# A change to a kernel

A Trainium2 kernel in raw Bass. Each change is traced through the code before it is run; then its result is given, and at the end why.

## The inputs

The reference program's inputs, by name, type and shape:

~~~text
x: float32 [8, 100, 512]
ctx_1024: float32 [8, 722, 512]
L0_xattn_w_q: float32 [512, 512]
L0_xattn_w_k: float32 [512, 512]
L0_xattn_w_v: float32 [512, 512]
L0_xattn_w_o: float32 [512, 512]
L0_ffn_gate_w: float32 [8, 512]
L0_ffn_balance_bias: float32 [8]
L0_ffn_w1: float32 [8, 1024, 512]
L0_ffn_w2: float32 [8, 512, 1024]
L1_xattn_Wq: float32 [512, 512]
L1_xattn_bq: float32 [512]
L1_xattn_Wk: float32 [512, 512]
L1_xattn_bk: float32 [512]
L1_xattn_Wv: float32 [512, 512]
L1_xattn_bv: float32 [512]
L1_xattn_Wo: float32 [512, 512]
L1_xattn_bo: float32 [512]
L1_ffn_Wg: float32 [8, 512]
L1_ffn_ln_scale: float32 [8, 512]
L1_ffn_ln_bias: float32 [8, 512]
L1_ffn_W1: float32 [8, 512, 128]
L1_ffn_b1: float32 [8, 128]
L1_ffn_W2: float32 [8, 128, 512]
L1_ffn_b2: float32 [8, 512]
~~~

## The kernel

This version passes the check below. Parts that the changes do not touch are left out, as marked.

~~~python
from contextlib import ExitStack
import concourse.bass as bass
import numpy as np
from concourse import mybir
NB, TQ, D = 8, 100, 512
NT = NB * TQ
NK = 722
NH, DH = 16, 32
NE = 8
HID0 = 1024
HID1 = 128
P = 128
C = D // P
HALF_K = NK // 2
# ... lines 15 to 21 left out
LN_EPS = 1e-5
def key_rows(t):
    return LAST_K if t == KT_TILES - 1 else P
UNITS = [("K", 0, 0), ("K", 0, 1), ("V", 0), ("V", 1), ("K", 1, 0), ("V", 2), ("K", 1, 1),
         ("K", 2, 0), ("V", 3), ("K", 2, 1), ("V", 4), ("K", 3, 0), ("V", 5), ("K", 3, 1)]
NU = len(UNITS)
V_FIRST = UNITS.index(("V", 0))
STEPS = NH + 2
K_UNIT = {(u[1], u[2]): n for n, u in enumerate(UNITS) if u[0] == "K"}
PAIR_LAST = [K_UNIT[(1, 1)], K_UNIT[(3, 1)]]
def pass_steps():
    width = [D if u[0] == "V" else HALF_K for u in UNITS]
    total, done = 3 * C * sum(width), 0
    steps = [[] for _ in range(NH)]
    for u in range(NU):
# ... lines 37 to 43 stand in the diff
for pair in range(2):
    assert PAIR_LAST[pair] in sum(ENDS_AT[8 * pair + 7:], [])
assert max(map(len, ENDS_AT)) <= 2
def build(nc, a):
    fp32, fp16, u32 = mybir.dt.float32, mybir.dt.float16, mybir.dt.uint32
    ALU = mybir.AluOpType
    ACT = mybir.ActivationFunctionType
    AX = mybir.AxisListType
    ctx = ExitStack()
    with ctx:
# ... lines 54 to 58 left out
        tok = sb("tok", [P, NB, D])
        xT = sb("xT", [P, 2, C, NT], fp16)
        xTf = sb("xTf", [P, C, NT])
        yT = xTf
        QT = xTf[:, :, :].rearrange("p c t -> p (c t)").bitcast(fp16).rearrange(
            "p (s c t) -> p s c t", s=2, c=C)
        W = sb("W", [P, 4, 2, C, D], fp16)
        ident = sb("ident", [P, P])
        ident16 = sb("ident16", [P, P], fp16)
# ... lines 68 to 71 left out
        padB = sb("padB", [P, 2, D], fp16)
        ones = sb("ones", [P, 2], fp16)
# ... lines 74 to 78 left out
        mv = sb("mv", [P, NB, 2])
        ve = sb("ve", [P, NB])
        mhalf = sb("mhalf", [P, 1])
        rstd = sb("rstd", [P, NB])
        red = sb("red", [P, NH // 2, DH])
        rowsum = sb("rowsum", [P, 2, NH])
        rrec = sb("rrec", [P, NH // 2])
        negmax = sb("negmax", [P, 2])
        AREA = 28144
        arena = sb("arena", [P, AREA])
# ... lines 89 to 94 left out
        ctxH = [part(C * NK, fp16).rearrange("p (s c n) -> p s c n", s=2, c=C) for _ in range(2)]
        KT = part(C * NK, fp16).rearrange("p (s g n) -> p s g n", s=2, g=C)
        kst_at = at[0]
        Kst = part(NH * NK // 2, fp16).rearrange("p (h n) -> p h n", h=NH)
        V = [part(KT_TILES * NH * DH, fp16).rearrange("p (t h s d) -> p t h s d", t=KT_TILES, h=NH, s=2)
             for _ in range(2)]
        qst_at = at[0]
        Qst = [part(NH * TQ // 2, fp16).rearrange("p (h q) -> p h q", h=NH) for _ in range(2)]
        pr_at = at[0]
        Pr = [part(KT_TILES * P) for _ in range(2)]
        PT = [part(KT_TILES * P, fp16).rearrange("p (s t q) -> p s t q", s=2, t=KT_TILES) for _ in range(2)]
# ... lines 106 to 111 left out
        boB = arena[:, pr_at:pr_at + D]
        at[0] = 0
        wf = part(C * HID0)
        w1 = part(C * HID0, fp16).rearrange("p (s c n) -> p s c n", s=2, c=C)
        hs = [part(HALF_T) for _ in range(4)]
        hp = hs[2:]
        hc = part(HT * NT, fp16).rearrange("p (s j t) -> p s j t", s=2, j=HT)
        comb = part(NE * NT).rearrange("p (e t) -> p e t", e=NE)
        w2 = part(C * HID0, fp16).rearrange("p (s j n) -> p s j n", s=2, j=HT)
# ... lines 121 to 128 left out
        g_c = part(NB * NE).rearrange("p (b e) -> p b e", b=NB)
        g_h = part(NB * NE, fp16).rearrange("p (s b e) -> p s b e", s=2, b=NB)
        g_n = part(NB)
        assert at[0] <= AREA
        wf1 = wf.rearrange("p (c n) -> p c n", c=C)
        wfe = wf.rearrange("p (c e n) -> p c e n", c=C, e=NE)
        w1e = w1[:, :, :, :].rearrange("p s c (e n) -> p s c e n", e=NE)
        Wflat = W[:, :, :, :, :].rearrange("p w s c n -> p (w s c n)")
# ... lines 137 to 144 stand in the diff
        LOGITS_OUT = (15, 20)
        SPREAD_BANKS = (O_BANK + 1, J_BANK + 1)
        x_in, ident_in, small_in, bias_in = sem("x_in"), sem("ident_in"), sem("small_in"), sem("bias_in")
        bo_in, bo_add, const_set, bias_split = sem("bo_in"), sem("bo_add"), sem("const_set"), sem("bias_split")
        pad_set, id16_set, lns_scaled = sem("pad_set"), sem("id16_set"), sem("lns_scaled")
        w_in = [sem(f"w_in{k}") for k in range(4)]
        w_hi, w_split, w_scaled = sem("w_hi"), sem("w_split"), sem("w_scaled")
        ln_st, ln_ag, ln_var, ln_rs, ln_out = sem("ln_st"), sem("ln_ag"), sem("ln_var"), sem("ln_rs"), sem("ln_out")
# ... lines 153 to 157 left out
        ctx_in, ctx_begun, ctx_hi, ctx_split = sem("ctx_in"), sem("ctx_begun"), sem("ctx_hi"), sem("ctx_split")
# ... lines 159 to 170 left out
        yt_ps, x_new = sem("yt_ps"), sem("x_new")
# ... lines 172 to 179 left out
        APPLY_AT = {2 * k + 6: k for k in range(6)}
        LNT_AT = {2 * k + 7: k for k in range(6)}
        def weight_chunks_at(s, layer, b):
            if b == NB - 2 and 4 <= s < 8:
                return [(layer, 3, s - 4)]
            if b == NB - 2 and layer == 0 and 8 <= s < 12:
                return [(1, 2, s - 8)]
            if b == NB - 1 and layer == 0 and 3 <= s < 11:
# ... lines 188 to 195 stand in the diff
                     {3: range(0, 3), 4: range(3, 5), 5: range(5, 8), 6: range(8, 11), 7: range(11, 13),
                      8: range(13, 16)})
        POOL_NORMS = 5
        POOL_CHUNKS = C // 2
        def expert_blocks_at(s, layer, b):
            if layer == 1 and b == NB - 1 and 3 <= s < 11:
                return [(n // NE, n % NE) for n in range(4 * (s - 3), 4 * (s - 2))]
            return []
# ... lines 204 to 206 left out
        def head(gb, par, h):
            return (gb, par, h) if h >= 0 else (gb - 1, 1 - par, h + NH)
        block = ctx.enter_context(nc.Block())
        @block.sync
        def _(sp):
# ... lines 212 to 218 left out
            def stack_q(b, par):
                for r in range(3):
                    for j in range(4):
                        src = QT[32 * j:32 * j + 32, r // 2, :, bass.ds(b * TQ, TQ)]
                        sp.dma_start(Qst[par][32 * r:32 * r + 32, j:NH:4, :], src).then_inc(qst_in[par], 16)
            def stack_k(gb, pair):
                sp.wait_ge(proj_lo, gb * NU + PAIR_LAST[pair] + 1)
# ... lines 226 to 236 left out
            sp.dma_start(biasF[0:1, 0, :], a["bq"]).then_inc(bias_in, 16)
            sp.dma_start(biasF[0:1, 1, :], a["bk"]).then_inc(bias_in, 16)
            sp.dma_start(biasF[32:33, 0, :], a["bq"]).then_inc(bias_in, 16)
            sp.dma_start(biasF[32:33, 1, :], a["bk"]).then_inc(bias_in, 16)
# ... lines 241 to 248 left out
            for layer in range(2):
# ... lines 250 to 255 left out
                if layer == 1:
                    sp.wait_ge(y_ps, 2 * C * NE)
                    sp.dma_start(boB[0:TQ, :], a["bo"].partition_broadcast(TQ)).then_inc(bo_in, 16)
# ... lines 259 to 276 left out
                if layer == 0:
                    sp.wait_ge(proj_ps, (NB - 1) * NU)
                    load_weights(1, 2)
                def next_weights():
# ... lines 281 to 283 left out
                    else:
                        sp.wait_ge(proj_ps, (g0 + NB - 1) * NU)
                        sp.dma_start(wf, a["w1_1"]).then_inc(wf_in, 16)
                next_stacks(NB - 2, g0 + NB - 2, 0, next_weights)
                sp.wait_ge(proj_ps, (g0 + NB) * NU)
# ... lines 289 to 308 left out
            for b in range(NB):
                sp.wait_ge(x_new, NB + b + 1)
# ... lines 311 to 313 left out
        def _(pool):
            def split_ctx(gb, par):
                pool.wait_ge(ctx_in, 16 * (gb + 1))
                pool.sem_inc(ctx_begun, 1)
                nc.gpsimd.tensor_copy(ctxH[par][:, 0, :, :], ctxF[:, :, :]).then_inc(ctx_hi, 1)
                pool.wait_ge(ctx_hi, gb)
                nc.gpsimd.tensor_tensor(ctxH[par][:, 1, :, :], ctxF[:, :, :], ctxH[par][:, 0, :, :], ALU.subtract)\
                    .then_inc(ctx_split, 1)
            def norm_root(n, b):
# ... lines 323 to 332 stand in the diff
                                        ALU.subtract, ALU.mult).then_inc(ln_out, 1)
            def rescale(weights):
                nc.gpsimd.tensor_scalar(weights, weights, W_SCALE, None, ALU.mult).then_inc(w_scaled, 1)
            def weight_scale(layer, k, c):
                pool.wait_ge(w_in[k], 16 * (layer + 1))
                rescale(Wf[layer][k][:, c, :])
            def w1_scale(k):
# ... lines 340 to 344 left out
                    .then_inc(w_split, 1)
            def w1_low(k):
                pool.wait_ge(fw_hi, k + 1)
                nc.gpsimd.tensor_tensor(w1[:, 1, k, :], wf1[:, k, :], w1[:, 0, k, :], ALU.subtract).then_inc(w1_begun, 1)
            pool.wait_ge(const_set, 1)
            for layer in range(2):
                g0 = layer * NB
# ... lines 352 to 358 stand in the diff
                        gb = g0 + 2 * i + par
                        pool.wait_ge(proj_ps, (gb + 1) * NU)
                        split_ctx(gb + 2, par)
                for s in range(STEPS):
# ... lines 363 to 374 stand in the diff
                        if layer == 1 and MOMENTS_AT[s] < POOL_NORMS:
                            norm_apply(3, MOMENTS_AT[s])
                norm_root(2 * layer + 1, NB - 1)
                if layer == 0:
                    pool.wait_ge(g_ps, 1)
                    nc.gpsimd.memset(yT[:, :, :], 0.0).then_inc(y_add, 2)
        @block.tensor
        def _(pe):
            mm = nc.tensor.matmul
            def bank(k, rows, cols):
                return psum[0:rows, k, 0:cols]
            def rows_transpose(k, b, done):
                for c in range(C):
                    last = nc.tensor.transpose(psum[:, k, c * TQ:(c + 1) * TQ],
                                               tok[0:TQ, b, c * P:(c + 1) * P], ident[0:TQ, 0:TQ])
                last.then_inc(done, 1)
            def three(out, lhs, rhs, first=True, last=True, passes=range(3)):
                n = len(lhs)
                for c in range(n):
                    for k in passes:
                        l_, r_ = lhs[c][k == 2], rhs[c][k == 1]
                        ins = mm(out, l_, r_, start=first and c == 0 and k == 0,
                                 stop=last and c == n - 1 and k == 2)
# ... lines 398 to 400 left out
            def queries(layer, us):
                for u in us:
# ... lines 403 to 409 left out
                    if layer == 1:
                        mm(out, padB[:, 0, g * P:(g + 1) * P], ones[:, 0:1].broadcast_to([P, HALF_T]),
                           start=True, stop=False)
                    cols = slice(g * P, (g + 1) * P)
                    three(out, [(W[:, 2, 0, c, cols], W[:, 2, 1, c, cols]) for c in range(C)],
                          [xT_of(c, slice(half * HALF_T, (half + 1) * HALF_T)) for c in range(C)],
                          first=layer == 0).then_inc(q_ps, 1)
            def project(layer, gb, par, u, c, passes=range(3), static_first=False):
                begins = c == 0 and passes[0] == 0
                if begins:
# ... lines 420 to 426 left out
                    else:
                        pe.wait_ge(proj_lo, gb * NU + u - 1)
# ... lines 429 to 431 left out
                ends = dict(first=c == 0, last=c == C - 1, passes=passes)
                if UNITS[u][0] == "K":
                    _, g, half = UNITS[u]
                    out = bank(k, P, HALF_K)
                    if layer == 1 and begins:
                        mm(out, padB[:, 1, g * P:(g + 1) * P], ones[:, 0:1].broadcast_to([P, HALF_K]),
# ... lines 438 to 440 left out
                    cols = slice(g * P, (g + 1) * P)
# ... lines 442 to 452 left out
            def score(gb, par, h, first):
                if h % 8 == 0:
                    pe.wait_ge(kst_in[h // 8], 192 * (gb + 1))
                if h > 0 or not first:
                    pe.wait_ge(probs, gb * NH + h)
                for half in range(2):
                    last = mm(psum[0:TQ, S_BANK + half, 0:HALF_K], Qst[par][0:96, h, :],
                              Kst[0:96, h, half * HALF_K:(half + 1) * HALF_K], start=True, stop=True)
                last.then_inc(scores, 1)
            def probs_transpose(gb, h, first):
                pe.wait_ge(probs, gb * NH + h + 1)
                for k in range(2):
                    if h > 0 or not first:
                        pe.wait_ge(pt_lo, 2 * (gb * NH + h) + k - 1)
                    for t in range(3):
                        last = nc.tensor.transpose(psum[:, T_BANK + k, t * TQ:(t + 1) * TQ],
                                                   Pr[h % 2][0:TQ, (3 * k + t) * P:(3 * k + t + 1) * P],
                                                   ident[0:TQ, 0:TQ])
                    last.then_inc(probsT, 1)
            def values(gb, par, h):
                if h == 0:
                    pe.wait_ge(proj_lo, (gb + 1) * NU)
                pe.wait_ge(pt_lo, 2 * (gb * NH + h + 1))
                half, k = h // 8, h % 8
                for t in range(KT_TILES):
                    r = key_rows(t)
                    for s in range(2):
                        last = mm(psum[:, O_BANK + half, k * 2 * DH:(k + 1) * 2 * DH],
# ... lines 481 to 483 left out
                last.then_inc(pv, 1)
            def output_transpose(layer, k):
# ... lines 486 to 489 left out
                elif k == 0:
                    pe.wait_ge(proj_lo, NB * (layer + 1) * NU)
# ... lines 492 to 498 left out
            def output_product(layer, k, half):
# ... lines 500 to 506 left out
                ins = three(bank(J_BANK + 1, TQ, D), [xT_of(c, slice(k * TQ, (k + 1) * TQ)) for c in cs],
                            [(W[:, 3, 0, c, :], W[:, 3, 1, c, :]) for c in cs], first=half == 0, last=half == 1)
# ... lines 509 to 519 left out
            def attend(layer, gb, par, first=False, more=True):
                pe.wait_ge(qst_in[par], (gb - par) * 96 + 192)
                for s in range(NH if more else STEPS):
                    if s < NH:
                        score(gb, par, s, first)
                    if (s > 0 or not first) and s <= NH:
# ... lines 526 to 539 left out
                    if not more and s >= NH:
                        for b in (2 * (s - NH), 2 * (s - NH) + 1):
                            gate(layer, b)
            def gate(layer, b):
# ... lines 544 to 550 left out
                for c in range(C):
                    last = mm(psum[0:TQ, O_BANK, b * NE:(b + 1) * NE], xTf[:, c, b * TQ:(b + 1) * TQ],
                              gateT[:, layer, c, :], start=c == 0, stop=c == C - 1)
                if b == NB - 1 or layer == 1 and b == NB // 2 - 1:
                    last.then_inc(g_ps, 1)
            def hidden_biases(e0):
# ... lines 557 to 559 left out
                for e in (e0, e0 + 1):
                    for c in range(C):
                        last = mm(hidden_bias[:, e:e + 1], wf1[:, c, e * P:(e + 1) * P],
                                  lnbT[:, c, e:e + 1], start=c == 0, stop=c == C - 1)
                if e0 == NE - 2:
                    last.then_inc(bh_ps, 1)
            def spread_gates(layer, ns):
                splits = 2 if layer == 0 else 1
                for n in ns:
# ... lines 569 to 576 left out
                    for k in range(4):
                        b = 4 * half + k
                        for s in range(splits):
                            last = mm(psum[:, SPREAD_BANKS[n % 2], k * TQ:(k + 1) * TQ],
                                      g_h[0:TQ, s, b, e:e + 1].broadcast_to([TQ, P]), ident16[0:TQ, 0:TQ],
                                      start=s == 0, stop=s == splits - 1)
                    last.then_inc(comb_ps, 1)
            def mask_rows():
                pe.wait_ge(bh_out, 1)
                pe.wait_ge(ts_lo, 4 * NB)
                for half in range(2):
                    for k in range(4):
                        last = mm(psum[0:NE, O_BANK + 2 * half, k * TQ:(k + 1) * TQ], g_c[0:TQ, 4 * half + k, :],
                                  ident[0:TQ, 0:TQ], start=True, stop=True)
                    last.then_inc(mask_ps, 1)
            def expert(xe, first, layer, between):
                pe.wait_ge(fw_split, 2 * xe + 1)
                for n in range(2 * HT):
# ... lines 595 to 599 left out
                    cols = slice(j * P, (j + 1) * P)
                    three(bank(n % 4, P, HALF_T), [(w1[:, 0, c, cols], w1[:, 1, c, cols]) for c in range(C)],
                          [xT_of(c, slice(half * HALF_T, (half + 1) * HALF_T)) for c in range(C)]).then_inc(h_ps, 1)
# ... lines 603 to 605 left out
                for u in range(2 * C):
# ... lines 607 to 610 left out
                    cols = slice(half * HALF_T, (half + 1) * HALF_T)
# ... lines 612 to 614 left out
                    for j in range(HT):
                        if m == 0:
                            pe.wait_ge(h_lo, xe * 2 * HT + half * HT + j + 1)
                        ins = three(out, [(w2[:, 0, j, m * P:(m + 1) * P], w2[:, 1, j, m * P:(m + 1) * P])],
                                    [tuple(hc[:, s, j, cols] for s in range(2))],
                                    first=j == 0 and layer == 0, last=j == HT - 1)
# ... lines 621 to 623 left out
            def y_rows(layer, b):
# ... lines 625 to 628 left out
                if b >= 2:
                    pe.wait_ge(x_new, NB * layer + b - 1)
                for c in range(C):
                    last = nc.tensor.transpose(psum[0:TQ, T_BANK + b % 2, c * P:(c + 1) * P],
                                               yT[:, c, b * TQ:(b + 1) * TQ], ident[:, :])
                last.then_inc(yt_ps, 1)
            pe.wait_ge(const_set, 1)
            for layer in range(2):
                g0 = layer * NB
                def units(us):
                    for u in us:
                        for c in range(C):
                            project(layer, g0, 0, u, c, static_first=True)
                def norm_rows(b):
                    if b >= 2:
                        pe.wait_ge(ts_lo, NB * 2 * layer + b - 1)
                    elif layer == 1:
                        pe.wait_ge(x_new, 7 + b)
                    pe.wait_ge(ln_out, NB * 2 * layer + b + 1)
                    rows_transpose(T_BANK + b % 2, b, ts_ps)
                units(range(0, 2))
                for u, bs in ((2, range(0, 4)), (3, range(4, 6)), (4, range(6, 8))):
                    if layer == 1:
# ... lines 652 to 665 stand in the diff
                    attend(layer, g0 + 2 * i + 1, 1)
                    attend(layer, g0 + 2 * i + 2, 0)
                attend(layer, g0 + NB - 3, 1)
                attend(layer, g0 + NB - 2, 0)
                attend(layer, g0 + NB - 1, 1, more=False)
                def last_rows():
                    output_transpose(layer, NB - 1)
                def last_product():
                    norm_transpose(layer, NB - 2)
                    output_product(layer, NB - 1, 0)
                    output_product(layer, NB - 1, 1)
                    for b in range(4, NB - 1):
                        gate(layer, b)
                def last_norm():
# ... lines 680 to 686 stand in the diff
                    expert(0, True, 0, {**tail, **spread})
                    with pe.Fori(1, NE) as e:
                        expert(e, False, 0, {})
                else:
                    def before_output():
                        pe.wait_ge(comb_out, 32)
                        pe.wait_ge(mask_out, 2)
                        pe.wait_ge(b2_split, 1)
                    expert(NE, True, 1, {
                        **tail, ("h", 3): [last_gate, lambda: spread_gates(1, SPREAD_AT[1][3])],
# ... lines 697 to 702 left out
        def _(act):
# ... lines 704 to 732 left out
            def unit_high(gb, par, u, very_first=False):
                act.wait_ge(proj_ps, gb * NU + u + 1)
# ... lines 735 to 740 left out
                else:
                    t = UNITS[u][1]
                    r = key_rows(t)
                    out, src = V[par][0:r, t, :, 0, :], psum[0:r, k, :].rearrange("p (h d) -> p h d", h=NH)
                nc.scalar.activation(out, src, copy, scale=UNSCALE).then_inc(proj_hi, 1)
            def probabilities(gb, par, h):
                act.wait_ge(maxed, gb * NH + h + 1)
# ... lines 748 to 751 left out
            def probsT_high(gb, h, first):
                if h >= 2 or not first:
                    act.wait_ge(pv, gb * NH + h - 1)
                for k in range(2):
                    act.wait_ge(probsT, 2 * (gb * NH + h) + k + 1)
# ... lines 757 to 759 left out
            def attend(layer, b, gb, par, first=False, more=True):
                last_batch = not more
                for s in range(NH if more else STEPS + 1):
                    if s == 0 and not first:
                        for u in ENDS_AT[NH - 1]:
# ... lines 765 to 772 left out
                    if (s > 0 or not first) and s <= NH:
                        probsT_high(*head(gb, par, s - 1)[::2], first)
                    if s < NH:
                        probabilities(gb, par, s)
                    for lay, k, c in weight_chunks_at(s, layer, b):
                        if last_batch:
                            n = 4 * k + c
                            act.wait_ge(w_scaled, n + 1)
                        weight_high(lay, k, c, 1.0 if last_batch else W_SCALE)
                    for c, e in expert_blocks_at(s, layer, b):
                        block_high(c, e)
# ... lines 784 to 791 stand in the diff
            def piece_high(xe, which, out, src, scale=W_SCALE):
                act.wait_ge(wf_in, 16 * (2 * xe + which + 1))
                nc.scalar.activation(out, src, copy, scale=scale).then_inc(fw_hi, 1)
            def w1_high(xe, k, scale=W_SCALE):
                piece_high(xe, 0, w1[:, 0, k, :], wf1[:, k, :], scale)
            def w2_high(xe, k):
                piece_high(xe, 1, w2[:, 0, 2 * k:2 * k + 2, :],
                           wf[:, 2 * k * D:(2 * k + 2) * D].rearrange("p (j n) -> p j n", j=2))
# ... lines 800 to 864 left out
            for layer in range(2):
                g0 = layer * NB
                def units(us):
                    for u in us:
                        unit_high(g0, 0, u, very_first=layer == 0)
                if layer == 0:
                    act.wait_ge(ctx_in, 16)
                    for c in range(C):
                        nc.scalar.activation(ctxH[0][:, 0, c, :], ctxF[:, c, :], copy).then_inc(ctx0_hi, 1)
                    for k in (0, 1):
# ... lines 875 to 881 stand in the diff
                    for c in range(C):
                        weight_high(0, 2, c)
# ... lines 884 to 892 stand in the diff
                    attend(layer, None, g0 + 2 * i + 1, 1)
                    attend(layer, None, g0 + 2 * i + 2, 0)
                attend(layer, NB - 3, g0 + NB - 3, 1)
                attend(layer, NB - 2, g0 + NB - 2, 0)
                attend(layer, NB - 1, g0 + NB - 1, 1, more=False)
                output_high(layer, NB - 1)
                if layer == 0:
# ... lines 900 to 905 left out
        def _(dve):
# ... lines 907 to 915 left out
                if c == C - 1 and e == NE - 1:
                    ins.then_inc(fw_split, 1)
            def norm_stats(n, b):
                v.bn_stats(bst[0:TQ, b, :], x[0:TQ, b, :]).then_inc(ln_st, 1)
            def norm_moments(n, b):
                dve.wait_ge(ln_st, NB * n + b + 1)
                v.bn_aggr(mv[0:TQ, b, :], bst[0:TQ, b, :]).then_inc(ln_ag, 1)
# ... lines 923 to 931 stand in the diff
                                ALU.subtract, ALU.mult).then_inc(ln_out, 1)
            def norm_low(n, b, k):
                dve.wait_ge(ts_hi, NB * n + b + 1)
                cols = slice(b * TQ, (b + 1) * TQ)
                low(xT[:, 1, :, cols], psum[:, k, 0:C * TQ].rearrange("p (c t) -> p c t", c=C), 1.0,
                    xT[:, 0, :, cols]).then_inc(ts_lo, 1)
            def output_low(layer, b):
                dve.wait_ge(ot_hi, NB * layer + b + 1)
                cols = slice(b * TQ, (b + 1) * TQ)
                low(xT[:, 1, :, cols], psum[:, J_BANK, 0:C * TQ].rearrange("p (c t) -> p c t", c=C), 1.0,
                    xT[:, 0, :, cols]).then_inc(ot_lo, 1)
            def output_add(layer, b):
                dve.wait_ge(o_ps, NB * layer + b + 1)
                if layer == 1:
                    dve.wait_ge(bo_add, NB)
                v.scalar_tensor_tensor(x[0:TQ, b, :], psum[0:TQ, J_BANK + 1, :], UNSCALE, x[0:TQ, b, :],
                                       ALU.mult, ALU.add).then_inc(o_add, 1)
            def output_stats(layer, b):
                dve.wait_ge(o_add, NB * layer + b + 1)
                norm_stats(2 * layer + 1, b)
            def queries_low(layer):
                for u in range(2 * C):
                    half, g = u // C, u % C
                    dve.wait_ge(q_hi, 8 * layer + u + 1)
# ... lines 956 to 961 stand in the diff
                if UNITS[u][0] == "K":
                    _, g, half = UNITS[u]
                    cols = slice(half * HALF_K, (half + 1) * HALF_K)
                    low(KT[:, 1, g, cols], psum[:, k, 0:HALF_K], UNSCALE, KT[:, 0, g, cols]).then_inc(proj_lo, 1)
                else:
                    t = UNITS[u][1]
                    r = key_rows(t)
                    low(V[par][0:r, t, :, 1, :], psum[0:r, k, :].rearrange("p (h d) -> p h d", h=NH), UNSCALE,
                        V[par][0:r, t, :, 0, :]).then_inc(proj_lo, 1)
            def row_max(gb, h):
                dve.wait_ge(scores, gb * NH + h + 1)
                v.tensor_reduce(negmax[0:TQ, h % 2:h % 2 + 1], psum[0:TQ, S_BANK:S_BANK + 2, 0:HALF_K], AX.XY, ALU.max,
                                negate=True).then_inc(maxed, 1)
            def probsT_low(gb, h):
                for k in range(2):
                    dve.wait_ge(pt_hi, 2 * (gb * NH + h) + k + 1)
# ... lines 978 to 980 left out
            def normalise(layer, b, gb, par, half):
                n = 2 * gb + half
                dve.wait_ge(pv, gb * NH + 8 * half + 8)
                v.reciprocal(rrec[0:TQ, :], rowsum[0:TQ, par, 8 * half:8 * half + 8]).then_inc(norm_chain, 1)
                v.tensor_reduce(red[0:TQ, :, :], psum[0:TQ, O_BANK + half, :].rearrange("q (h s d) -> q h d s", h=8, s=2),
                                AX.X, ALU.add).then_inc(norm_chain, 1)
                dve.wait_ge(norm_chain, 2 * n + 2)
                w = D // 2
                out = tok[0:TQ, bass.ds(b, 1), half * w:(half + 1) * w].rearrange("q o (h d) -> q (o h) d", h=8)
                v.tensor_tensor(out, red[0:TQ, :, :], rrec[0:TQ, :].unsqueeze(2).broadcast_to([TQ, 8, DH]), ALU.mult)\
                    .then_inc(attn_rows, 1)
            def value_bias(b, gb):
                dve.wait_ge(attn_rows, 2 * gb + 2)
                rows = tok[0:TQ, bass.ds(b, 1), :].rearrange("q o d -> q (o d)")
                v.tensor_tensor(rows, rows, bvB[0:TQ, :], ALU.add).then_inc(attn_out, 1)
# ... lines 996 to 999 left out
            def attend(layer, b, gb, par, first=False, more=True, split_out=False):
                last_batch = not more
                for s in range(NH if more else STEPS + 1):
                    if last_batch and s in ADD_AT:
                        output_add(layer, ADD_AT[s])
                    if s < NH:
                        row_max(gb, s)
                    if last_batch and s - 1 in OT_AT:
                        output_low(layer, OT_AT[s - 1])
                    if last_batch and s - 1 in LNT_AT:
                        norm_low(2 * layer + 1, LNT_AT[s - 1], J_BANK)
                    if s == 0 and not first:
                        for u in ENDS_AT[NH - 1]:
# ... lines 1013 to 1016 left out
                    if (s > 0 or not first) and s <= NH:
# ... lines 1018 to 1025 left out
                    if last_batch:
                        if s in ADD_AT:
                            output_stats(layer, ADD_AT[s])
                        if s in MOMENTS_AT:
                            norm_moments(2 * layer + 1, MOMENTS_AT[s])
                            norm_variance(2 * layer + 1, MOMENTS_AT[s])
                        if s in APPLY_AT and (layer == 0 or APPLY_AT[s] >= POOL_NORMS):
                            norm_apply(2 * layer + 1, APPLY_AT[s])
                    if split_out:
                        for chunk in weight_chunks_at(s, layer, NB - 2):
                            weight_low(*chunk)
# ... lines 1037 to 1045 stand in the diff
                for b in bs:
                    last = v.max(g_m[0:TQ, b, :], src[0:TQ, b, :])
                last.then_inc(g_chain, 1)
                dve.wait_ge(g_chain, n + 1)
                for b in bs:
                    last = v.max_index(g_i[0:TQ, b, :], g_m[0:TQ, b, :], src[0:TQ, b, :])
                last.then_inc(g_chain, 1)
                dve.wait_ge(g_chain, n + 2)
                rows = slice(bs[0], bs[-1] + 1)
                v.tensor_copy(g_f[0:TQ, rows, :], g_i[0:TQ, rows, :]).then_inc(g_chain, 1)
                dve.wait_ge(g_chain, n + 3)
            full = [TQ, NB, NE]
            expert_ids = eid[0:TQ, :, :].broadcast_to(full)
            logits = psum[0:TQ, O_BANK, 0:NB * NE].rearrange("q (b e) -> q b e", b=NB)
            def route_two():
                dve.wait_ge(g_exp, 1)
                v.tensor_scalar(g_1[0:TQ, :, :], g_e[0:TQ, :, :], 1.0, None, ALU.add).then_inc(g_chain, 1)
# ... lines 1063 to 1066 left out
                v.tensor_tensor(g_1[0:TQ, :, :], expert_ids, g_f[0:TQ, :, 0:1].broadcast_to(full),
                                ALU.is_equal).then_inc(g_chain, 1)
                v.tensor_tensor(g_2[0:TQ, :, :], expert_ids, g_f[0:TQ, :, 1:2].broadcast_to(full),
                                ALU.is_equal).then_inc(g_chain, 1)
                v.tensor_tensor(g_n[0:TQ, :], g_m[0:TQ, :, 0], g_m[0:TQ, :, 1], ALU.add).then_inc(g_chain, 1)
                dve.wait_ge(g_chain, 8)
                v.tensor_tensor(g_c[0:TQ, :, :], g_1[0:TQ, :, :], g_2[0:TQ, :, :], ALU.add).then_inc(g_chain, 1)
                v.tensor_scalar(g_n[0:TQ, :], g_n[0:TQ, :], 1e-6, None, ALU.add).then_inc(g_chain, 1)
# ... lines 1075 to 1078 left out
                v.tensor_tensor(g_c[0:TQ, :, :], g_1[0:TQ, :, :], g_m[0:TQ, :, 0:1].broadcast_to(full),
# ... lines 1080 to 1085 left out
            def logits_out(half):
                rows = slice(4 * half, 4 * half + 4)
                dve.wait_ge(g_ps, 2 + half)
                v.tensor_copy(g_s[0:TQ, rows, :], logits[:, rows, :]).then_inc(g_chain, 1)
            def route_one(half):
                bs = range(4 * half, 4 * half + 4)
                rows = slice(bs[0], bs[-1] + 1)
                n = LOGITS_OUT[half]
                dve.wait_ge(g_chain, n)
                find_top(n, g_s, bs)
                ids = eid[0:TQ, :, :].broadcast_to([TQ, 4, NE])
                best = g_f[0:TQ, rows, 0:1].broadcast_to([TQ, 4, NE])
                v.tensor_tensor(g_c[0:TQ, rows, :], ids, best, ALU.is_equal).then_inc(g_chain, 1)
                v.tensor_tensor(g_h[0:TQ, 0, rows, :], ids, best, ALU.is_equal).then_inc(g_done, 1)
# ... lines 1100 to 1106 left out
            def y_sum(xe, u):
                half, m = u // C, u % C
                cols = slice(half * HALF_T, (half + 1) * HALF_T)
                dve.wait_ge(y_mul, xe * 2 * C + u + 1)
                v.tensor_tensor(yT[:, m, cols], yT[:, m, cols], ytmp[u % 2], ALU.add).then_inc(y_add, 1)
            def y_pieces(xe, us):
                for u in us:
                    y_scale(xe, u)
                    if u % 2 == 1:
                        y_sum(xe, u - 1)
# ... lines 1117 to 1126 stand in the diff
                ins = low(w2[:, 1, 2 * k:2 * k + 2, :].rearrange("p j n -> p (j n)"),
                          wf[:, 2 * k * D:(2 * k + 2) * D], W_SCALE,
                          w2[:, 0, 2 * k:2 * k + 2, :].rearrange("p j n -> p (j n)"))
                if k == C - 1:
                    ins.then_inc(fw_split, 1)
            def last_rows(layer):
                output_add(layer, NB - 1)
                output_stats(layer, NB - 1)
                norm_moments(2 * layer + 1, NB - 1)
                norm_variance(2 * layer + 1, NB - 1)
                norm_apply(2 * layer + 1, NB - 1)
            def expert0(xe, first):
                if not first:
                    for k in range(C):
                        w1_low(xe, k)
                        y_pieces(xe - 1, (2 * k, 2 * k + 1))
                for n in range(2 * HT):
                    half, j = n // HT, n % HT
                    dve.wait_ge(h_act, xe * 2 * HT + n + 1)
                    cols = slice(half * HALF_T, (half + 1) * HALF_T)
# ... lines 1147 to 1149 left out
                    if first and n == 1:
                        last_rows(0)
                    if first and n == 2:
                        norm_low(1, NB - 1, J_BANK)
                    if first and n == 3:
                        dve.wait_ge(g_ps, 1)
                        v.tensor_tensor(g_e[0:TQ, :, :], logits, bal[0:TQ, :, :].broadcast_to(full), ALU.add)\
# ... lines 1157 to 1162 left out
            def expert1():
                def low_half(n):
                    half, j = n // HT, n % HT
                    cols = slice(half * HALF_T, (half + 1) * HALF_T)
# ... lines 1167 to 1169 left out
                v.tensor_tensor(biasH[:, :], hidden_bias, b1T[:, :], ALU.add).then_inc(bh_out, 1)
                logits_out(0)
                norm_low(3, NB - 2, J_BANK)
                last_rows(1)
# ... lines 1174 to 1194 left out
            def x_update(layer, b):
                dve.wait_ge(yt_ps, NB * layer + b + 1)
                v.tensor_tensor(x[0:TQ, b, :], psum[0:TQ, T_BANK + b % 2, :], x[0:TQ, b, :], ALU.add)\
                    .then_inc(x_new, 1)
            v.memset(padB[:, :, :], 0.0).then_inc(bias_split, 1)
            v.memset(mhalf[:, :], -0.5)
            v.memset(ones[:, :], 1.0).then_inc(const_set, 1)
            def query_biases():
                dve.wait_ge(bias_in, 64)
                dve.wait_ge(bias_split, 1)
                v.tensor_scalar(padB[0:1, :, :], biasF[0:1, :, :], W_SCALE, None, ALU.mult)
                v.tensor_scalar(biasHi[32:33, :, :], biasF[32:33, :, :], W_SCALE, None, ALU.mult).then_inc(bias_split, 1)
                dve.wait_ge(bias_split, 2)
                low(padB[32:33, :, :], biasF[32:33, :, :], W_SCALE, biasHi[32:33, :, :]).then_inc(bias_split, 1)
                dve.wait_ge(bias_split, 3)
            for layer in range(2):
                g0 = layer * NB
                n0 = 2 * layer
                def unit(u):
                    unit_low(g0, 0, u)
                if layer == 0:
                    for c in range(C):
                        dve.wait_ge(ctx0_hi, c + 1)
                        ins = v.tensor_tensor(ctxH[0][:, 1, c, :], ctxF[:, c, :], ctxH[0][:, 0, c, :], ALU.subtract)
                    ins.then_inc(ctx_split, 1)
                    for k in (0, 1):
# ... lines 1221 to 1275 stand in the diff
                    attend(layer, 2 * i + 1, g0 + 2 * i + 1, 1)
                    attend(layer, 2 * i + 2, g0 + 2 * i + 2, 0)
# ... lines 1278 to 1285 stand in the diff
                        expert0(e, False)
                    y_pieces(NE - 1, range(2 * C))
                else:
                    expert1()
                    for us, bs in ((range(0, 6), range(0, 4)), (range(6, 8), range(4, 8))):
                        for u in us:
                            half, m = u // C, u % C
                            dve.wait_ge(y_ps, 2 * C * NE + u + 1)
                            v.tensor_scalar(yT[:, m, half * HALF_T:(half + 1) * HALF_T], psum[:, 4 + u % 4, 0:HALF_T],
                                            UNSCALE, None, ALU.mult).then_inc(y_mul, 1)
                        for b in bs:
# ... lines 1297 to 1337 left out
~~~

## The check

Each version is built for the chip and then run in the instruction-level simulator with its race detector on. The run must end, and the outputs must be finite and agree with the reference within bounds. A version can fail by a data race, a semaphore race, a deadlock, NaN or inf, wrong values, a read of memory that it has not written, or a refusal by the build. The simulator fills memory that was never written with NaN and refuses most reads of bytes that still belong to an earlier tile.

## Change 1, to the kernel above

~~~diff
--- before.py
+++ after.py
@@ -37,7 +37,7 @@
         for c in range(C):
             for k in range(3):
                 done += width[u]
-                steps[(done * NH - 1) // total].append((u, c, k))
+                steps[(done * NH - total // 8) // total].append((u, c, k))
     return steps
 PASSES_AT = pass_steps()
 ENDS_AT = [[u for u, c, k in step if (c, k) == (C - 1, 2)] for step in PASSES_AT]
@@ -137,8 +137,8 @@
         b2f = Wflat[:, 0:2 * D].bitcast(fp32)
         b2h = Wflat[:, 2 * D:4 * D].rearrange("p (s n) -> p s n", s=2)
         maskT = Wflat[:, 4 * D:4 * D + NT]
-        biasF = tok[:, 0:2, :]
-        biasHi = tok[:, 2, :].bitcast(fp16).rearrange("p (s n) -> p s n", s=2)
+        biasF = tok[:, 5:7, :]
+        biasHi = tok[:, 7, :].bitcast(fp16).rearrange("p (s n) -> p s n", s=2)
         psum = ctx.enter_context(nc.psum_tensor("psum", [P, 8, 512], fp32))
         S_BANK, T_BANK, O_BANK, J_BANK = 0, 2, 4, 6
         hidden_bias = psum[:, O_BANK, NB * NE:NB * NE + NE]
@@ -188,8 +188,8 @@
                 return [(1, (s - 3) // C, (s - 3) % C)]
             return []
         def expert_chunks_at(s, layer, b):
-            if layer == 0 and b == NB - 1 and 12 <= s < 16:
-                return [s - 12]
+            if layer == 0 and b == NB - 1 and 11 <= s < 15:
+                return [s - 11]
             return []
         SPREAD_AT = ({9: range(0, 2), 10: range(2, 4), 11: range(4, 6), 12: range(6, 8), 13: range(8, 10),
                       14: range(10, 13), 15: range(13, 16)},
@@ -323,10 +323,11 @@
                 pool.wait_ge(ln_var, NB * n + b + 1)
                 nc.gpsimd.tensor_tensor(rstd[0:TQ, b:b + 1], ve[0:TQ, b:b + 1], mhalf[0:TQ, :], ALU.pow)\
                     .then_inc(ln_rs, 1)
-            def norm_roots(n):
-                pool.wait_ge(ln_var, NB * n + NB)
-                nc.gpsimd.tensor_tensor(rstd[0:TQ, :], ve[0:TQ, :], mhalf[0:TQ, :].broadcast_to([TQ, NB]), ALU.pow)\
-                    .then_inc(ln_rs, NB)
+            def norm_roots(n, half):
+                rows = slice(4 * half, 4 * half + 4)
+                pool.wait_ge(ln_var, NB * n + 4 * half + 4)
+                nc.gpsimd.tensor_tensor(rstd[0:TQ, rows], ve[0:TQ, rows], mhalf[0:TQ, :].broadcast_to([TQ, 4]), ALU.pow)\
+                    .then_inc(ln_rs, 4)
             def norm_apply(n, b):
                 pool.wait_ge(ln_rs, NB * n + b + 1)
                 nc.gpsimd.tensor_scalar(tok[0:TQ, b, :], x[0:TQ, b, :], mv[0:TQ, b, 0:1], rstd[0:TQ, b:b + 1],
@@ -352,7 +353,8 @@
                 if layer == 1:
                     pool.wait_ge(h_ps, 2 * HT * NE)
                     split_ctx(g0, 0)
-                norm_roots(2 * layer)
+                norm_roots(2 * layer, 0)
+                norm_roots(2 * layer, 1)
                 split_ctx(g0 + 1, 1)
                 with pool.Fori(0, 3) as i:
                     for par in range(2):
@@ -363,12 +365,12 @@
                     for chunk in weight_chunks_at(s + 1, layer, NB - 1):
                         weight_scale(*chunk)
                     for k in expert_chunks_at(s + 1, layer, NB - 1):
-                        if k < POOL_CHUNKS:
+                        if k >= C - POOL_CHUNKS:
                             w1_scale(k)
                     for chunk in weight_chunks_at(s, layer, NB - 1):
                         weight_low(*chunk)
                     for k in expert_chunks_at(s, layer, NB - 1):
-                        if k < POOL_CHUNKS:
+                        if k >= C - POOL_CHUNKS:
                             w1_low(k)
                     if s in MOMENTS_AT:
                         norm_root(2 * layer + 1, MOMENTS_AT[s])
@@ -652,14 +654,14 @@
                         for b in bs:
                             y_rows(0, b)
                     units([u])
-                units(range(5, 7))
+                units([5])
                 pe.wait_ge(ident_in, 16)
                 for b in range(NB):
                     norm_rows(b)
                     if b % 2 == 1:
-                        units([7 + b // 2])
+                        units([6 + b // 2])
                 queries(layer, range(2 * C))
-                units(range(11, NU))
+                units(range(10, NU))
                 pe.wait_ge(pad_set, layer + 1)
                 attend(layer, g0, 0, first=True)
                 with pe.Fori(0, 2) as i:
@@ -680,7 +682,9 @@
                     norm_transpose(layer, NB - 1)
                 def last_gate():
                     gate(layer, NB - 1)
-                tail = {("h", 0): [last_rows], ("h", 1): [last_product], ("h", 2): [last_norm], ("h", 3): [last_gate]}
+                if layer == 0:
+                    last_rows()
+                tail = {("h", 0): [last_rows] if layer == 1 else [], ("h", 1): [last_product], ("h", 2): [last_norm], ("h", 3): [last_gate]}
                 if layer == 0:
                     spread = {("h", n): [lambda ns=ns: spread_gates(0, ns)] for n, ns in SPREAD_AT[0].items()}
                     spread["y", 0] = [lambda: pe.wait_ge(comb_out, 16)]
@@ -784,8 +788,8 @@
                     for k in expert_chunks_at(s, layer, b):
                         if k == 0:
                             act.wait_ge(w_split, w_count(1, 1, 3))
-                        if k < POOL_CHUNKS:
-                            act.wait_ge(w_scaled, 2 * C + k + 1)
+                        if k >= C - POOL_CHUNKS:
+                            act.wait_ge(w_scaled, C + POOL_CHUNKS + k + 1)
                             w1_high(0, k, 1.0)
                         else:
                             w1_high(0, k)
@@ -875,7 +879,7 @@
                         for c in range(C):
                             weight_high(0, k, c)
                     act.wait_ge(w_split, w_count(0, 1, 3))
-                units(range(0, 7))
+                units(range(0, 6))
                 if layer == 0:
                     act.wait_ge(ident_in, 16)
                     nc.scalar.activation(ident16[:, :], ident[:, :], copy).then_inc(id16_set, 1)
@@ -884,9 +888,9 @@
                 for b in range(NB):
                     norm_high(2 * layer, b, T_BANK + b % 2, False)
                     if b % 2 == 1:
-                        units([7 + b // 2])
+                        units([6 + b // 2])
                 queries_high(layer)
-                units(range(11, NU))
+                units(range(10, NU))
                 act.wait_ge(pad_set, layer + 1)
                 attend(layer, 0, g0, 0, first=True)
                 with act.Fori(0, 2) as i:
@@ -923,9 +927,12 @@
             def norm_variance(n, b):
                 dve.wait_ge(ln_ag, NB * n + b + 1)
                 v.tensor_scalar(ve[0:TQ, b:b + 1], mv[0:TQ, b, 1:2], LN_EPS, None, ALU.add).then_inc(ln_var, 1)
-            def norm_variances(n):
-                dve.wait_ge(ln_ag, NB * n + NB)
-                v.tensor_scalar(ve[0:TQ, :], mv[0:TQ, :, 1], LN_EPS, None, ALU.add).then_inc(ln_var, NB)
+            def norm_half(n, half):
+                rows = slice(4 * half, 4 * half + 4)
+                for b in range(4 * half, 4 * half + 4):
+                    norm_moments(n, b)
+                dve.wait_ge(ln_ag, NB * n + 4 * half + 4)
+                v.tensor_scalar(ve[0:TQ, rows], mv[0:TQ, rows, 1], LN_EPS, None, ALU.add).then_inc(ln_var, 4)
             def norm_apply(n, b):
                 dve.wait_ge(ln_rs, NB * n + b + 1)
                 v.tensor_scalar(tok[0:TQ, b, :], x[0:TQ, b, :], mv[0:TQ, b, 0:1], rstd[0:TQ, b:b + 1],
@@ -956,6 +963,10 @@
                     cols = slice(half * HALF_T, (half + 1) * HALF_T)
                     low(QT[:, 1, g, cols], psum[:, O_BANK + u % 2, 0:HALF_T], Q_UNSCALE, QT[:, 0, g, cols])\
                         .then_inc(q_lo, 1)
+                    if layer == 1:
+                        if u == 0:
+                            dve.wait_ge(bo_in, 16)
+                        v.tensor_tensor(x[0:TQ, u, :], x[0:TQ, u, :], boB[0:TQ, :], ALU.add).then_inc(bo_add, 1)
             def unit_low(gb, par, u):
                 dve.wait_ge(proj_hi, gb * NU + u + 1)
                 k = J_BANK + u % 2
@@ -1037,9 +1048,6 @@
                     if last_batch:
                         for c, e in expert_blocks_at(s, layer, NB - 1):
                             block_low(c, e)
-                        if s == NH:
-                            for k in range(POOL_CHUNKS, C * (layer == 0)):
-                                w1_low(0, k, first=True)
                 if last_batch:
                     finish_rows(layer, b, gb, par)
             def find_top(n, src, bs=range(NB)):
@@ -1117,10 +1125,11 @@
                         y_sum(xe, u)
             def w1_low(xe, k, first=False):
                 dve.wait_ge(fw_hi, 8 * xe + k + 1)
-                if first and k == C - 1:
+                last = C - 1 - POOL_CHUNKS * first
+                if first and k == last:
                     dve.wait_ge(w1_begun, POOL_CHUNKS)
                 ins = low(w1[:, 1, k, :], wf1[:, k, :], W_SCALE, w1[:, 0, k, :])
-                if k == C - 1:
+                if k == last:
                     ins.then_inc(fw_split, 1)
             def w2_low(xe, k, done):
                 dve.wait_ge(fw_hi, done)
@@ -1221,55 +1230,67 @@
                         for c in range(C):
                             weight_low(0, k, c)
                     dve.wait_ge(x_in, 16)
-                    for b in range(NB):
+                    norm_stats(0, 0)
+                    norm_stats(0, 1)
+                    unit(0)
+                    norm_stats(0, 2)
+                    norm_stats(0, 3)
+                    unit(1)
+                    norm_half(0, 0)
+                    unit(2)
+                    for b in range(4, NB):
                         norm_stats(0, b)
-                unit(0)
-                unit(1)
-                for u, bs in ((2, range(0, 4)), (3, range(4, 6)), (4, range(6, 8))):
-                    if layer == 1:
+                    for u in (3, 4):
+                        unit(u)
+                    norm_apply(0, 0)
+                    norm_apply(0, 1)
+                    unit(5)
+                else:
+                    def update(bs):
                         for b in bs:
                             x_update(0, b)
-                    if u < 4:
-                        unit(u)
-                if layer == 1:
-                    for b in range(NB):
-                        dve.wait_ge(x_new, b + 1)
-                        norm_stats(2, b)
-                        if b == 3:
-                            unit(4)
-                else:
+                    def stats(bs):
+                        for b in bs:
+                            dve.wait_ge(x_new, b + 1)
+                            norm_stats(2, b)
+                    unit(0)
+                    unit(1)
+                    update(range(0, 4))
+                    unit(2)
+                    stats(range(0, 4))
+                    norm_half(2, 0)
+                    update(range(4, 6))
+                    unit(3)
+                    update(range(6, 8))
                     unit(4)
-                for b in range(NB):
-                    norm_moments(n0, b)
-                norm_variances(n0)
-                if layer == 0:
-                    query_biases()
-                unit(5)
-                for b in range(4):
-                    norm_apply(n0, b)
-                unit(6)
+                    norm_apply(2, 0)
+                    norm_apply(2, 1)
+                    stats(range(4, 6))
+                    unit(5)
+                    stats(range(6, 8))
+                norm_half(n0, 1)
+                norm_apply(n0, 2)
+                norm_apply(n0, 3)
                 for b in range(NB):
                     norm_low(n0, b, T_BANK + b % 2)
                     if b % 2 == 1:
                         if layer == 0:
                             weight_low(0, 2, b // 2)
+                            if b == 1:
+                                query_biases()
                         if b < 4:
                             norm_apply(n0, b + 3)
                             norm_apply(n0, b + 4)
-                        unit(7 + b // 2)
+                        unit(6 + b // 2)
                 queries_low(layer)
                 if layer == 0:
                     dve.wait_ge(small_in, 16 * 8)
                     v.tensor_scalar(lnsT[:, :, :], lnsT[:, :, :], W_SCALE, None, ALU.mult).then_inc(lns_scaled, 1)
-                else:
-                    dve.wait_ge(bo_in, 16)
-                    for b in range(NB):
-                        v.tensor_tensor(x[0:TQ, b, :], x[0:TQ, b, :], boB[0:TQ, :], ALU.add).then_inc(bo_add, 1)
                 for k in range(2):
                     v.memset(Pr[k][0:TQ, NK:KT_TILES * P], 0.0)
                     ins = v.memset(PT[k][:, :, :, TQ:P], 0.0)
                 ins.then_inc(pad_set, 1)
-                for u in range(11, NU):
+                for u in range(10, NU):
                     unit(u)
                 attend(layer, 0, g0, 0, first=True)
                 with dve.Fori(0, 2) as i:
@@ -1278,8 +1299,15 @@
                 attend(layer, NB - 3, g0 + NB - 3, 1)
                 attend(layer, NB - 2, g0 + NB - 2, 0, split_out=True)
                 attend(layer, NB - 1, g0 + NB - 1, 1, more=False)
-                norm_apply(2 * layer + 1, NB - 2)
-                output_low(layer, NB - 1)
+                if layer == 0:
+                    for k in range(C - POOL_CHUNKS):
+                        w1_low(0, k, first=True)
+                        if k == 0:
+                            output_low(0, NB - 1)
+                    norm_apply(1, NB - 2)
+                else:
+                    norm_apply(3, NB - 2)
+                    output_low(1, NB - 1)
                 if layer == 0:
                     expert0(0, True)
                     with dve.Fori(1, NE) as e:
~~~

### Trace

1. The hunks in order.
- `pass_steps`: index numerator becomes `done * NH - total // 8`; fills `PASSES_AT` and `ENDS_AT`, used by the projections in banks `J_BANK + u % 2`.
- `biasF`, `biasHi`: tok rows 0-2 become rows 5-7.
- `expert_chunks_at`: steps 12-15 become 11-14.
- `norm_roots` by halves: `ln_var`, `ln_rs` step by 4.
- Pool takes chunks `k >= C - POOL_CHUNKS` (2, 3) instead of 0, 1: `w_scaled`, `w1_begun`.
- PE: unit 5 alone, then 6-9 between norm rows, then 10-13. ACT and DVE match.
- PE: layer 0 calls `last_rows()` before the expert.
- DVE: `norm_half`, the `bo` add inside `queries_low`, `w1_low` order, new prologue order, `output_low(0, NB - 1)` between two lows.

2. `pass_steps` by hand. `HALF_K` is 361, V units are 512 wide, C is 4. UNITS has 8 K and 6 V, so `sum(width)` = 2888 + 3072 = 5960, and `total` = 12 * 5960 = 71520; `total // 8` = 8940.
- First trip: u=0, c=0, k=0, done = 361. 361 * 16 = 5776; 5776 - 8940 = -3164; -3164 // 71520 = -1. The line is then `steps[-1].append((0, 0, 0))`, which Python accepts and which is `steps[15]`.
- Second trip: done = 722, 11552 - 8940 = 2612, index 0. So (0,0,1) opens step 0.
- Middle: unit 6 ends at done = 35760, half of total; 8 - 0.125 floors to 7, so the assert on `PAIR_LAST[0]` with `ENDS_AT[7:]` holds.
- Last: 16 - 0.125 floors to 15; unit 13 ends in step 15 and the second assert holds. With 8940 taken off, unit ends are spaced as before, and no step takes three unit ends: the smallest unit is 4332 wide against 4470 per step. The build asserts stay quiet.
So unit 0's opening pass sits in the last step, ahead of unit 13's passes there. Step 15 starts at done above 67608; unit 13 starts at 67188, so it holds unit 13's passes 2 to 11, counting from 0, plus the stray (0,0,0); unit 12 ends in step 14.

3. What does the missing opener do to unit 0 in step 0? `begins = c == 0 and passes[0] == 0`. How lines 526-539 group passes is left out, but (0,0,0) is not in `PASSES_AT[0]`, so any call for (u=0, c=0) there has passes from 1. `begins` is False, so the waits under `if begins:` are skipped, `pe.wait_ge(proj_lo, gb * NU + u - 1)` among them. In `three`, `start=first and c == 0 and k == 0` never holds, so no matmul of unit 0 clears the written bits in step 0.

4. Which bank, and who still uses it? ACT, DVE use `k = J_BANK + u % 2`; unit 0 is in bank 6, as is unit 12 (V5) of the batch before. Before the first `attend`, PE issues units 10 to 13. For unit 13 the `begins` wait asks proj_lo at least 12 in that form (lines 420-426 partly left out), which covers unit 11 only. Then `attend(layer, g0, 0, first=True)` waits on `qst_in`, and `score` waits `kst_in[0]` at 192, which `stack_k` starts after `proj_lo` reaches `PAIR_LAST[0] + 1` = 7. With `first`, score 0 has no `probs` wait, and the probs transpose is skipped at s=0. `pad_set` is raised by DVE before its units 10-13. Nothing printed makes PE wait for proj_lo = 13 before step 0's passes.

5. The readers: ACT reads unit 12 in `nc.scalar.activation(out, src, copy, scale=UNSCALE).then_inc(proj_hi, 1)` with `src = psum[0:r, k, :]`; DVE then reads the same bank in `low(V[par]...)`. After unit 13's matmuls and score 0, PE writes (0,0,1) of the next batch into bank 6 while those reads may be running. The wait that ordered them hangs on `begins`. The Trainium skill's PSUM page says that a TensorE write and a ScalarE or VectorE read of one bank and quadrant at once is a collision, and that it is not arbitrated. This pair is unordered: a data race.

6. The same question at the other end, step 15. PE runs (0,0,0) with `begins` True; its wait is proj_lo at least gb * NU - 1 for the batch being projected, met long before. It writes bank 6 with start=True. Unit 12 of that same batch ended in step 14, and ACT and DVE drain a unit's bank after its end. The proper guard for bank 6 after unit 12 would need proj_lo of gb * NU + 13; the waits shown for step 15 (`probs` for heads, `pt_lo`) do not name it. Whether other waits order ACT and DVE there depends on left-out loop lines 765-772, 1013-1025. A second race is likely.

7. Apart from races, are the values right? Unit 0's passes from k=1 on add to unit 12's leftover, since its bits are set, and the hi-by-hi product for c=0 is added only at step 15, after `proj_ps` for unit 0 fired and K was split. KT of every later batch would be wrong. Values fail on every schedule, should the run get to its end.

8. Bias rows: `biasF` at tok 5, 6 is written by DMA; `query_biases` runs at b == 1 after applies of rows 0-3 and before `norm_apply(n0, 4)` and 5, and ends in `dve.wait_ge(bias_split, 3)`. Rows 5-7 are still free then.

9. Weight chunks: eight `w_scaled` come from weight chunks, then k=2 makes 9, and ACT waits C + 2 + 2 + 1 = 9; k=3 gives 10. DVE's last first-pass chunk is C - 1 - 2 = 1, with `w1_begun` at 2. The counts agree.

10. Halves: `ln_var` rises 4 then 8, `ln_rs` likewise, and Pool's second root waits NB*n+8. DVE's `norm_apply(0, 0)` waits ln_rs 1, which needs only the first half, finished earlier. No cycle is seen.

11. The `bo` add: `bo_in` 16 is waited at u == 0, eight adds give `bo_add` 8 in total as before, boB lies on Pr, and the Pr memset follows on DVE. The readers of x in `norm_apply(2, b)` are earlier on the DVE queue, and DVE's `q_hi` wait ahead of each add comes behind PE's waits for their `ln_out`. `last_rows()` early on PE: lines 486-498 are left out, so it is not judged.

12. Weighing. The negative index is certain, arises at the first trip and takes the opener and its wait away from unit 0. The first effect met is the unordered PE write into bank 6 against ACT's and DVE's reads of unit 12 at the first `attend`. Wrong values come after that, should the run get to its end. A race report is forecast, with wrong values as the alternative if a left-out wait happens to order bank 6.

Verdict before the run: it fails with a data race (chance of passing: 3 in 100).

### Result

The version failed with a data race.

~~~text
RaceCondition: Single-core race (core 0)
READ(arena) without proper synchronization with prior op WRITE(arena) which is Pool instruction #9, but this READ is only synchronized with Pool instructions through #7.
Prior Instruction I-735 :  PL TensorTensor wait:S[ctx_hi]>=1 out=[dt.float16@arena_set+14440:[[56288, 128], [1, 2888]]] in=[dt.float32@arena_set:[[28144, 128], [1, 2888]], dt.float16@arena_set+11552:[[56288, 128], [1, 2888]]] op=AluOpType.subtract  update:S[ctx_split]++1
Current Instruction I-1251 :  PE Matmult out=[dt.float32@psum_set+3072:[[4096, 128], [1, 361]]] in=[dt.float16@arena_set+14440:[[56288, 128], [1, 361]], dt.float16@W_set:[[16384, 128], [1, 128]]] start_tensor_calc=False stop_tensor_calc=False tile_size=(128, 128) tile_position=(0, 0) 
~~~

## Trying a fix

Steps 2 and 3 found it: index -1 strips unit 0's opener and its waits. The unordered pair is another: start=False Matmult into bank 6 (psum 3072) reads `ctxH[1]` low, Pool #9's output; PE is ordered through #7 only. Clamping the numerator at zero restores the opener.

~~~diff
--- before.py
+++ after.py
@@ -38,5 +38,5 @@
             for k in range(3):
                 done += width[u]
-                steps[(done * NH - total // 8) // total].append((u, c, k))
+                steps[max(done * NH - total // 8, 0) // total].append((u, c, k))
     return steps
 PASSES_AT = pass_steps()
~~~

Only the first numerator, -3164, is negative, so only (0, 0, 0) moves, to the front of step 0. Unit 0 then opens with its waits and start=True. Unit ends stay at most two per step, and both pair asserts hold. Unit 1 now also opens in step 0; its drain wait looks satisfiable. The early `last_rows()` and other reordered waits remain a risk because their left-out lines cannot be checked. Chance of passing: 83 in 100.

The patched version passed the check.

The run confirms the clamp and the forecast's counts; it was in the simulator, not on a chip. The patch cures the fault without adding a semaphore or giving up a hunk; (0, 0, 0) merely stays in step 0. Unit 1 opens in step 0 by the change, not by the patch: at done = 4693 the failing version gave 66148 // 71520 = 0 already. The change's other hunks passed together; none was proven alone.

## Why change 1 failed

The deciding rule is that a read must be ordered after the write it needs; it comes from the message, the index from the code. The wait that orders this read after Pool's `ctx_split` write is in no printed line; that it hangs on the opener is borne out by the patched run, in which only the opener's place differs. Before the change `done * NH - 1` gave 5775 // 71520 = 0, which kept the opener in step 0. A chip is harmed too: by the Trainium skill's architecture page, engines synchronize only through semaphores, and by its PSUM page a matmul without the first flag adds where the bit is set.

The trace in hindsight. The cause was right, the pair was not. Steps 2 and 3 decided it.

- Step 2: "unit 13's passes 2 to 11" is false. Pass 1 ends at 67188 + 722 = 67910, above 67608, so it is 1 to 11.
- Step 7: the hi-by-hi product "is added only at step 15" is false for layer 0. There `start` holds, so it overwrites. Its words "add to unit 12's leftover" also fit only a layer's first `attend`: in later ones step 0 finds in bank 6 what step 15 wrote there.
- Step 12: "first effect met" as bank 6 is false. The message names PE's read of `ctxH[1]`.

The bank 6 races of steps 4 to 6 and the wrong values were not reported, since the run stopped at the first race; those steps lean on left-out lines. In the patched version the opener is back in step 0, so its waits are no longer skipped and the stray start flag in step 15 is gone. Steps 8 to 10 are supported by its pass in the simulator.

To carry over. When a change lowers a computed list index, evaluate its smallest value for a negative result, which Python counts from the end, so that -1 is the last list. Then list every wait and start flag that hangs on the displaced element, operand waits as well as bank waits.
